# A change to a kernel

A Trainium2 kernel in raw Bass. Each change is traced through the code before it is run; then its result is given, and at the end why.

## The inputs

From the reference program:

~~~python
kernel_name = 'mk_seq_postln_d1_jaxref_r8_635b28'
~~~

The reference program's inputs, by name, type and shape:

~~~text
L0_attn_hidden_states: float32 [4, 256, 512]
L0_attn_in_proj_w: float32 [18560, 512]
L0_attn_conv_w: float32 [10240, 1, 4]
L0_attn_conv_b: float32 [10240]
L0_attn_dt_bias: float32 [128]
L0_attn_A_log: float32 [128]
L0_attn_D: float32 [128]
L0_attn_norm_w: float32 [8192]
L0_attn_out_proj_w: float32 [512, 8192]
L0_ffn_gate_wq: int32 [1376, 512]
L0_ffn_gate_scale: float32 [1376]
L0_ffn_up_wq: int32 [1376, 512]
L0_ffn_up_scale: float32 [1376]
L0_ffn_down_wq: int32 [512, 1376]
L0_ffn_down_scale: float32 [512]
~~~

## The kernel

This version passes the check below. Parts that the changes do not touch are left out, as marked.

~~~python
from contextlib import ExitStack
import numpy as np
import concourse.bass as bass
from concourse import mybir
P = 128
F32, F32R, BF16, I32 = mybir.dt.float32, mybir.dt.float32r, mybir.dt.bfloat16, mybir.dt.int32
ALU = mybir.AluOpType
ACT = mybir.ActivationFunctionType
AX = mybir.AxisListType
BATCH, L, HID = 4, 256, 512
TOK = BATCH * L
NH, HD, NG, NST = 128, 64, 8, 128
DIN = NH * HD
TAPS = 4
EPS = 1e-5
KC = HID // P
TT = TOK // P
NBLK = DIN // P
GB = NBLK // NG
HALF = TOK // 2
# ... lines 21 to 29 left out
def build(nc, hid_t, hid_n, dt_pack, bc_pack, in_pack, out_pack, gu_pack, down_pack, ffn_scale,
# ... lines 31 to 33 left out
    with ExitStack() as ctx:
        def sb(name, shape, dt=F32):
            return ctx.enter_context(nc.sbuf_tensor(name, shape, dt))
        def sem(name):
            return ctx.enter_context(nc.semaphore(name))
        x_hi = sb("x_hi", [P, KC, TOK])
        x_lo = sb("x_lo", [P, KC, TOK])
        w_raw = sb("w_raw", [P, 2, 1034])
        w_hi = sb("w_hi", [P, 2, 1024])
        w_lo = sb("w_lo", [P, 2, 1024])
        wo_raw = sb("wo_raw", [P, 2, 514])
        wo_hi = sb("wo_hi", [P, GB, HID])
        wo_lo = sb("wo_lo", [P, GB, HID])
        prm = sb("prm", [P, 2, 10])
        work = sb("work", [P, (GB + 4) * TOK])
        y_sb = work[:, 0:GB * TOK].rearrange("p (k t) -> p k t", k=GB)
# ... lines 50 to 53 left out
        dt_relu, dt_e, dt_l, dt_t = (work[:, (3 + i) * TOK:(4 + i) * TOK] for i in range(4))
        yt_hi = sb("yt_hi", [P, 2, 4, P])
        yt_lo = sb("yt_lo", [P, 2, 4, P])
# ... lines 57 to 62 left out
        xc = sb("xc", [P, 2, HALF])
# ... lines 64 to 68 left out
        scan_ones = sq[:, 0:L // P, :].rearrange("p a b -> p (a b)")
# ... lines 70 to 83 left out
        ip = ctx.enter_context(nc.psum_tensor("ip", [P, 2, 512], F32))
        tr = ctx.enter_context(nc.psum_tensor("tr", [P, 2, 512], F32))
        df = ctx.enter_context(nc.psum_tensor("df", [P, 2, 512], F32))
        yp = ctx.enter_context(nc.psum_tensor("yp", [P, 2, 512], F32))
        SS = 448
        x_in, c_in, acc_in, g_in = [sem(f"x_in{c}") for c in range(KC)], sem("c_in"), sem("acc_in"), sem("g_in")
        raw_in = [sem("raw_in_even"), sem("raw_in_odd")]
        wo_in = [sem("wo_in_even"), sem("wo_in_odd")]
# ... lines 92 to 94 left out
        pool_const, x_hi_done, x_lo_done = sem("pool_const"), sem("x_hi_done"), sem("x_lo_done")
        w_hi_done, w_lo_done, prm_done = sem("w_hi_done"), sem("w_lo_done"), sem("prm_done")
        wo_scaled = sem("wo_scaled")
        wo_hi_done, wo_lo_done = sem("wo_hi_done"), sem("wo_lo_done")
        ip_done, ip_free = sem("ip_done"), sem("ip_free")
        dt_pool = sem("dt_pool")
        dt_act, dt_dve, dt_ready, parts_done = sem("dt_act"), sem("dt_dve"), sem("dt_ready"), sem("parts_done")
# ... lines 102 to 106 left out
        y_free, y_mul = sem("y_free"), sem("y_mul")
        yhi_done, ylo_done, yt_used = sem("yhi_done"), sem("ylo_done"), sem("yt_used")
        sq_done, red_done, ss_done, ms_done, inv_done = (sem(n) for n in ("sq_done", "red_done", "ss_done", "ms_done", "inv_done"))
        out_done, out_free = sem("out_done"), sem("out_free")
# ... lines 111 to 114 left out
        f_raw_in, fd_raw_in = [sem("f_raw_in_even"), sem("f_raw_in_odd")], [sem("fd_raw_in_even"), sem("fd_raw_in_odd")]
        f_hi, f_lo, fd_hi, fd_lo = sem("f_hi"), sem("f_lo"), sem("fd_hi"), sem("fd_lo")
        fg_done, fu_done, fg_evac, fh_done = sem("fg_done"), sem("fu_done"), sem("fg_evac"), sem("fh_done")
        h_hi, h_lo, h_used, fo_done, fo_free, fo_step = (sem(n) for n in ("h_hi", "h_lo", "h_used", "fo_done", "fo_free", "fo_step"))
# ... lines 119 to 124 stand in the diff
        def _(sp):
            sp.dma_start(w_raw[:, 0, 0:HID], dt_pack[:, 0:HID]).then_inc(raw_in[0], 16)
            for c in range(KC):
# ... lines 128 to 136 left out
            def raw_free(s):
                sp.wait_ge(w_lo_done, s - 1)
# ... lines 139 to 149 left out
            sp.wait_ge(x_lo_done, KC)
            sp.dma_start(acc[:, :, :], hid_n).then_inc(acc_in, 16)
            load_bc(3, 1)
            with sp.Fori(2, 4) as pair:
# ... lines 154 to 161 left out
            def load_out(k, par):
                sp.wait_ge(y_free, k * 2)
                sp.wait_ge(wo_lo_done, k * 2)
                sp.dma_start(wo_raw[:, par, :], out_pack[k]).then_inc(wo_in[par], 16)
# ... lines 166 to 169 left out
            sp.dma_start(wo_raw[:, 0, :], out_pack[0]).then_inc(wo_in[0], 16)
# ... lines 171 to 178 left out
            for par in range(2):
                sp.wait_ge(g_stored[par], 16 * NG // 2)
            sp.dma_start(g_sb[:, :, :], g_scratch[0]).then_inc(g_in, 16)
            def one(k, par, ahead=2):
                if ahead >= 2:
                    load_in(k + 2, 1 - par)
                if ahead >= 1:
                    load_out(k + 1, 1 - par)
                    for q in range(2):
                        sp.wait_ge(diff_done, k * 8 + 4 * (q + 1))
                        load_sv(k + 1, q)
            with sp.Fori(0, NG - 1) as g:
# ... lines 191 to 193 left out
                sp.wait_ge(m_done, (g + 1) * (8 * GB))
# ... lines 195 to 199 left out
            def load_gu(n, par):
                if isinstance(n, int) and n < 2:
                    sp.wait_ge(w_lo_done, NBLK + 9)
# ... lines 203 to 205 left out
            def load_down(n, par):
                if isinstance(n, int) and n == 0:
                    sp.wait_ge(wo_lo_done, 2 + 2 * NBLK)
                    sp.wait_ge(y_free, 2 + 2 * NBLK)
                    sp.wait_ge(wo_hi_done, NBLK)
# ... lines 211 to 219 left out
            with sp.Fori(1, LATE // 2) as pair:
# ... lines 221 to 226 left out
            sp.wait_ge(red_done, NG * TT + 1)
# ... lines 228 to 231 left out
            with sp.Fori(0, TT) as t:
# ... lines 233 to 235 left out
        def _(pool):
# ... lines 237 to 239 left out
            def split_lo(s, par, cols, taps):
                if taps:
                    pool.wait_ge(ip_free, (s - 1) * 4 - 2)
                pool.wait_ge(w_hi_done, s + 1)
                pool.tensor_tensor(r(w_lo[:, par, 0:cols]), w_raw[:, par, 0:cols], w_hi[:, par, 0:cols],
                                   ALU.subtract).then_inc(w_lo_done, 1)
                if taps:
                    pool.tensor_scalar(prm[:, par, 0:taps], w_raw[:, par, 1024:1024 + taps], 0.5, None,
                                       ALU.mult).then_inc(prm_done, 1)
# ... lines 249 to 253 left out
            def mask_g(g, par):
                m = mask[:, :].rearrange("p (a c) -> p a c", a=3)
                for b in range(BATCH):
                    pool.wait_ge(g_evac, g * 4 + (b + 3))
                    o = g_stage[:, par, b, :].rearrange("p (a c) -> p a c", a=3)
                    pool.tensor_tensor(o, o, m, ALU.mult).then_inc(g_masked, 1)
            pool.wait_ge(w_hi_done, 1)
            pool.tensor_tensor(r(w_lo[:, 0, 0:HID]), w_raw[:, 0, 0:HID], w_hi[:, 0, 0:HID],
                               ALU.subtract).then_inc(w_lo_done, 1)
            pool.sem_inc(prm_done, 1)
            pool.sem_inc(wo_lo_done, 2)
            pool.sem_inc(y_mul, FIRST)
            pool.wait_ge(w_hi_done, 2)
            pool.tensor_tensor(r(w_lo[:, 1, :]), w_raw[:, 1, 0:1024], w_hi[:, 1, :], ALU.subtract).then_inc(w_lo_done, 1)
# ... lines 268 to 275 stand in the diff
            pool.tensor_tensor(dt_l[:, :], dt_l[:, :], dt_relu[:, :], ALU.add).then_inc(dt_ready, 1)
            pool.wait_ge(dt_ready, 1)
            pool.tensor_scalar(dt_t[:, :], dt_l[:, :], rate[:, 0:1], -1.0, ALU.mult, ALU.mult).then_inc(dt_pool, 1)
            mask_g(0, 0)
            with pool.Fori(2, 4) as pair:
# ... lines 281 to 289 left out
            def inverse_roots(g, final=False):
                for t in range(TT):
                    pool.wait_ge(ms_done, g * TT + (t + 2))
                    pool.tensor_tensor(inv[:, t:t + 1], ms[:, t:t + 1], neg_half[:, t:t + 1],
                                       ALU.pow).then_inc(inv_done, 1)
                    if final:
                        inverse_std(t)
            def gated(k, q, par, kk, g):
                o = slice(q * HALF, (q + 1) * HALF)
                pool.wait_ge(ylo_done, g * (2 * TT) + 1)
                pool.wait_ge(ip_free, k * 4 + (37 + q))
                pool.wait_ge(y_free, k * 2 + (q + 3))
                pool.tensor_tensor(y_sb[:, bass.ds(kk, 1), o], x_act[:, par, o].unsqueeze(1),
                                   g_act[:, par, o].unsqueeze(1), ALU.mult).then_inc(y_mul, 1)
            def one(k, par, kk, g, ahead=True):
                pool.wait_ge(wo_hi_done, k + 1)
                pool.tensor_tensor(r(wo_lo[:, bass.ds(kk, 1), :]), wo_raw[:, par, 0:HID].unsqueeze(1),
                                   wo_hi[:, bass.ds(kk, 1), :], ALU.subtract).then_inc(wo_lo_done, 2)
                if ahead:
                    split_lo(k + 11, 1 - par, 1024, 5)
                gated(k, 0, par, kk, g)
                gated(k, 1, par, kk, g)
            with pool.Fori(0, NG - 1) as g:
                with pool.Fori(0, GB // 2) as pair:
                    for par in range(2):
                        one(g * GB + pair * 2 + par, par, pair * 2 + par, g)
                inverse_roots(g)
            with pool.Fori(0, GB // 2 - 1) as pair:
                for par in range(2):
                    one(pair * 2 + ((NG - 1) * GB + par), par, pair * 2 + par, NG - 1)
            for par in range(2):
                one(NBLK - 2 + par, par, GB - 2 + par, NG - 1, ahead=False)
            inverse_roots(NG - 1, final=True)
# ... lines 323 to 325 left out
        def _(act):
            act.sem_inc(exp_done, 2)
            act.sem_inc(g_evac, 2)
            act.sem_inc(fg_evac, FIRST)
            act.wait_ge(raw_in[0], 16)
            act.copy(r(w_hi[:, 0, 0:HID]), w_raw[:, 0, 0:HID]).then_inc(w_hi_done, 1)
            for c in range(KC):
                act.wait_ge(x_in[c], 16)
                act.copy(r(x_hi[:, c, :]), x_raw[:, c, :]).then_inc(x_hi_done, 1)
            def split_hi(s, par):
                act.wait_ge(raw_in[par], (s - par) * 8 + 16)
                act.wait_ge(ip_done, (s - 2) * 4 + 2)
                act.copy(r(w_hi[:, par, :]), w_raw[:, par, 0:1024]).then_inc(w_hi_done, 1)
            act.wait_ge(raw_in[1], 16)
            act.copy(r(w_hi[:, 1, :]), w_raw[:, 1, 0:1024]).then_inc(w_hi_done, 1)
            act.wait_ge(c_in, 16 * 8)
            act.activation(rate[:, :], dtp[:, 1:2], ACT.Exp).then_inc(dt_act, 1)
            for q in range(2):
                act.wait_ge(ip_done, q + 1)
                act.activation(dt_e[:, q * HALF:(q + 1) * HALF], ip[:, q, :], ACT.Abs,
                               bias=dtp[:, 0:1]).then_inc(dt_act, 1)
            act.wait_ge(dt_act, 3)
            act.activation(dt_e[:, :], dt_e[:, :], ACT.Exp, scale=-1.0).then_inc(dt_act, 1)
            act.wait_ge(dt_act, 4)
            act.activation(dt_l[:, :], dt_e[:, :], ACT.Ln, bias=ones[:, 0:1]).then_inc(dt_act, 1)
# ... lines 351 to 357 stand in the diff
                act.activation(dst, xc[:, buf, :], ACT.Tanh).then_inc(tanh_done, 1)
            def stage_g(g, par, first=False):
                for b in range(BATCH):
                    act.wait_ge(g_mm, g * 4 + (b + 1))
                    if b == 0 and not first:
                        act.wait_ge(g_stored[par], (g - par) * 8)
                    act.copy(g_stage[:, par, b, :], df[:, b % 2, 0:SC]).then_inc(g_evac, 1)
            def conv_bc(s, par, stage=0):
# ... lines 366 to 372 stand in the diff
                        i = j - 1
                        tanh(s * 4 + (i - 2), i % 2, x_act[:, i // 2, (i % 2) * HALF:(i % 2 + 1) * HALF])
            split_hi(2, 0)
            conv_bc(1, 1)
            split_hi(3, 1)
            conv_bc(2, 0, stage=1)
            split_hi(4, 0)
            conv_bc(3, 1, stage=1)
            with act.Fori(2, 4) as pair:
                for par in range(2):
                    split_hi(pair * 2 + (1 + par), 1 - par)
                    conv_bc(pair * 2 + par, par, stage=2)
            split_hi(9, 1)
            conv_bc(8, 0, stage=2)
            def gate_tanh(k, q, par):
                act.wait_ge(ip_done, k * 4 + (37 + q))
# ... lines 389 to 395 stand in the diff
            act.wait_ge(prm_done, 10)
            x_tap0(0, 0, 0)
            x_tap0(0, 1, 0)
# ... lines 399 to 403 left out
            def decay(k, b, heads=(0, 1)):
                act.wait_ge(diag_done, k * 4 + (b + 1))
                for h in heads:
# ... lines 407 to 413 stand in the diff
                act.activation(wo_raw[:, par, 0:HID], wo_raw[:, par, 0:HID], ACT.Copy,
                               scale=wo_raw[:, par, HID:HID + 1]).then_inc(wo_scaled, 1)
                if ahead:
                    act.wait_ge(prm_done, k + 11)
                    x_tap0(k + 1, 0, nxt)
                decay(k, 1)
                act.wait_ge(wo_scaled, k + 1)
                act.wait_ge(out_done, g * TT + 1)
                act.copy(r(wo_hi[:, bass.ds(kk, 1), :]), wo_raw[:, par, 0:HID].unsqueeze(1)).then_inc(wo_hi_done, 1)
                if ahead:
                    act.wait_ge(y_mul, k * 2 + 1)
                    x_tap0(k + 1, 1, nxt)
                    x_tanh(k + 1, 0, nxt)
                decay(k, 2)
                if ahead == 2:
                    split_hi(k + 11, nxt)
                if ahead:
                    gate_tanh(k + 1, 0, nxt)
                decay(k, 3, heads=(0,))
# ... lines 433 to 460 stand in the diff
                act.wait_ge(f_raw_in[par], (n - par) * 8 + 16)
                if isinstance(n, int) and n < 2:
                    act.wait_ge(ip_done, seq_of(NBLK + 9))
                else:
                    act.wait_ge(fu_done, n * 2 - 2)
                act.copy(r(w_hi[:, par, :]), w_raw[:, par, 0:1024].bitcast(I32)).then_inc(f_hi, 1)
            def turned_hi(t):
                act.wait_ge(xt_done, t + 1)
# ... lines 469 to 483 stand in the diff
                act.copy(r(dst), wo_raw[:, par, 0:HID].bitcast(I32)).then_inc(fd_hi, 1)
            def gate_out(n, q):
                act.wait_ge(fg_done, n * 2 + (q + 1))
                act.wait_ge(fh_done, n * 2 + (q + 1))
                act.copy(xc[:, 0, :], ip[:, 0, :]).then_inc(fg_evac, 1)
            turned_hi(TT - 2)
            turned_hi(TT - 1)
            act.wait_ge(out_done, NG * TT + 1)
            down_hi(0, 0, wo_hi[:, 0, :])
            down_hi(1, 1, wo_hi[:, 1, :])
            gate_out(0, 0)
            gate_out(0, 1)
            with act.Fori(1, LATE // 2) as pair:
                for par in range(2):
# ... lines 498 to 500 left out
                    down_hi(n, par, wo_hi[:, bass.ds(n, 1), :])
# ... lines 502 to 508 left out
            def h_split(t, c, par):
# ... lines 510 to 512 left out
                elif c == 2 or not (isinstance(t, int) and t == 0):
                    act.wait_ge(h_used, t * 2 + c // 2)
                act.copy(r(yt_hi[:, par, 0:nb, :]), h_sb[:, 4 * c:4 * c + nb, bass.ts(t, P)]).then_inc(h_hi, 1)
            act.wait_ge(fh_done, 2 * FB + 1)
            for c in range(2):
                h_split(0, c, c % 2)
            for n in range(LATE, FB):
                down_hi(n, n % 2, x_hi[:, n - LATE, 0:HID])
# ... lines 521 to 523 left out
            with act.Fori(1, TT // 2) as pair:
                for i in range(6):
                    h_split(pair * 2 + i // 3, i % 3, i % 2)
        @block.vector
# ... lines 528 to 534 stand in the diff
                dve.tensor_tensor(r(x_lo[:, c, :]), x_raw[:, c, :], x_hi[:, c, :], ALU.subtract).then_inc(x_lo_done, 1)
            dve.wait_ge(c_in, 16 * 8)
            for q in range(2):
                dve.wait_ge(ip_done, q + 1)
                dve.wait_ge(dt_act, q + 2)
                dve.tensor_scalar(dt_relu[:, q * HALF:(q + 1) * HALF], ip[:, q, :], dtp[:, 0:1], 0.0,
# ... lines 541 to 547 stand in the diff
                    dve.wait_ge(conv_done, c * 2 + (s - 1))
                dve.scalar_tensor_tensor(o[:, :, s:], i[:, :, :L - s], prm[:, par, col + 3 - s:col + 4 - s],
                                         o[:, :, s:], ALU.mult,
                                         ALU.add).then_inc(conv_done if s < TAPS - 1 else ip_free, 1)
            def taps(*unit):
                for s in range(1, TAPS):
                    tap(unit[0], s, *unit[1:])
            def silu(c, buf, dst):
                dve.wait_ge(tanh_done, c + 1)
                dve.scalar_tensor_tensor(dst, dst, 1.0, xc[:, buf, :], ALU.add, ALU.mult).then_inc(silu_done, 1)
# ... lines 558 to 564 stand in the diff
            conv_bc(1, 1)
            dve.wait_ge(dt_act, 4)
            dve.tensor_scalar(dt_t[:, :], dt_e[:, :], 1.0, 1.0, ALU.add, ALU.subtract).then_inc(dt_dve, 1)
            dve.wait_ge(dt_act, 5)
            dve.wait_ge(dt_dve, 1)
# ... lines 570 to 577 stand in the diff
            dve.wait_ge(pool_const, 2)
# ... lines 579 to 589 stand in the diff
            with dve.Fori(2, 4) as pair:
                for par in range(2):
# ... lines 592 to 600 stand in the diff
                dve.wait_ge(gtanh_done, k * 2 + (q + 1))
                o = g_act[:, par, q * HALF:(q + 1) * HALF]
                dve.scalar_tensor_tensor(o, o, 1.0, ip[:, q, :], ALU.add, ALU.mult).then_inc(ip_free, 1)
            def x_times_dt(k, q, par):
                dve.wait_ge(tr_done, k * 2 + (3 + q))
                o = xs[:, par, 4 * q:4 * q + 4, :].rearrange("p t (h d) -> p t h d", h=2)
                i = tr[:, q, :].rearrange("p (t h d) -> p t h d", t=4, h=2)
                d = dt_tok[:, 4 * q:4 * q + 4, bass.ds(k * 2, 2)].unsqueeze(3).broadcast_to([P, 4, 2, HD])
                dve.tensor_tensor(o, i, d, ALU.mult).then_inc(tr_free, 1)
# ... lines 610 to 613 left out
            gate(0, 0, 0)
            gate(0, 1, 0)
# ... lines 616 to 620 left out
            x_times_dt(0, 0, 0)
            x_times_dt(0, 1, 0)
            def score(k, b, h):
                u = 2 * b + h
                dve.wait_ge(exp_done, k * 8 + (u + 3))
                dve.scalar_tensor_tensor(m_sb[:, u % 4, :], m_sb[:, u % 4, :], 1.0, g_sb[:, b, :],
                                         ALU.min, ALU.mult).then_inc(m_done, 1)
            def y_skip(k, q, par):
                x = x_act[:, par, q * HALF:(q + 1) * HALF]
                dve.wait_ge(diag_done, k * 4 + (2 * q + 4))
                dve.scalar_tensor_tensor(x, x, wo_raw[:, par, HID + 1:HID + 2], yp[:, q, :],
                                         ALU.mult, ALU.add).then_inc(y_free, 1)
            def one(k, par, g, ahead=True, last=False):
                nxt = 1 - par
                dve.wait_ge(g_in, g * 16 + 16)
                score(k, 0, 0)
                score(k, 0, 1)
                for b in (1, 2):
                    if ahead:
                        x_tap(k + 1, b - 1, 1, nxt)
                        if b == 2:
                            x_silu(k + 1, 0, nxt)
                    score(k, b, 0)
                    if ahead:
                        x_tap(k + 1, b - 1, 2, nxt)
                    score(k, b, 1)
                    if ahead:
                        x_tap(k + 1, b - 1, 3, nxt)
# ... lines 649 to 665 stand in the diff
                    t, b0 = chunk_tile(c)
                    dve.wait_ge(yhi_done, g * (2 * TT) + (c + 1))
                    dve.tensor_tensor(r(yt_lo[:, c % 2, :, :]), y_sb[:, b0:b0 + 4, t * P:(t + 1) * P],
                                      yt_hi[:, c % 2, :, :], ALU.subtract).then_inc(ylo_done, 1)
                def sum_squares(t):
                    dve.wait_ge(sq_done, g * TT + (t + 1))
                    dve.wait_ge(ss_done, g * TT + (t + 1))
                    dve.tensor_reduce(red[:, :], sq[:, :, :].rearrange("p k t -> p t k"), AX.X,
# ... lines 674 to 680 stand in the diff
                    gu_lo(1, 1)
                for t in range(TT):
                    dve.wait_ge(ss_done, g * TT + (t + 2))
                    dve.tensor_scalar(ms[:, t:t + 1], df[:, 0, SS + t:SS + t + 1], 1.0 / (GB * P), 4 * EPS,
                                      ALU.mult, ALU.add).then_inc(ms_done, 1)
# ... lines 686 to 688 left out
                    dve.wait_ge(out_done, g * TT + (t + 2))
                    dve.wait_ge(inv_done, g * TT + (t + 1))
                    dve.scalar_tensor_tensor(acc[:, t, :], ip[:, t % 2, :], inv[:, t:t + 1], acc[:, t, :],
                                             ALU.mult, ALU.add).then_inc(out_free, 1)
# ... lines 693 to 699 stand in the diff
                        normalize(t)
            def moments(n):
                t = n % TT
# ... lines 703 to 707 left out
            def normalize(n):
                t = n % TT
                dve.wait_ge(ln_inv, n + 1)
                dve.tensor_scalar(acc[:, t, :], acc[:, t, :], mv[:, t, 0:1], std_inv[:, t:t + 1], ALU.subtract,
                                  ALU.mult).then_inc(normed, 1)
            def turned_lo(t):
                dve.wait_ge(xt_hi, t + 1)
                o = slice(t * P, (t + 1) * P)
                dve.tensor_tensor(r(x_lo[:, :, o]), tr[:, t % 2, :].rearrange("p (k t) -> p k t", k=KC),
                                  x_hi[:, :, o], ALU.subtract).then_inc(xt_lo, 1)
            def gu_lo(n, par):
                dve.wait_ge(f_hi, n + 1)
                dve.tensor_tensor(r(w_lo[:, par, :]), w_raw[:, par, 0:1024].bitcast(I32), w_hi[:, par, :],
                                  ALU.subtract).then_inc(f_lo, 1)
            dve.wait_ge(acc_in, 16)
            with dve.Fori(0, NG - 1) as g:
                with dve.Fori(0, GB // 2 - 1) as pair:
                    for par in range(2):
                        one(g * GB + pair * 2 + par, par, g)
                one(g * GB + (GB - 2), 0, g)
                one(g * GB + (GB - 1), 1, g, last=True)
                burst(g)
            with dve.Fori(0, GB // 2 - 1) as pair:
                for par in range(2):
                    one(pair * 2 + ((NG - 1) * GB + par), par, NG - 1)
            one(NBLK - 2, 0, NG - 1)
            one(NBLK - 1, 1, NG - 1, ahead=False, last=True)
            burst(NG - 1, final=True)
            def down_lo(n, par, dst, hi):
# ... lines 737 to 740 left out
                dve.tensor_tensor(r(dst), src, hi, ALU.subtract).then_inc(fd_lo, 1)
            def times_up(n, q):
                dve.wait_ge(fg_evac, n * 2 + (q + 2))
                dve.wait_ge(fu_done, n * 2 + (q + 1))
                dve.scalar_tensor_tensor(h_sb[:, bass.ds(n, 1), q * HALF:(q + 1) * HALF], ip[:, 1, :].unsqueeze(1),
                                         fsc[:, 0, bass.ds(n, 1)], xc[:, 0, :].unsqueeze(1), ALU.mult,
                                         ALU.mult).then_inc(fh_done, 1)
            dve.tensor_tensor(fsc[:, 0, :], fsc[:, 0, :], fsc[:, 1, :], ALU.mult).then_inc(fsc_done, 1)
            turned_lo(TT - 2)
            turned_lo(TT - 1)
            down_lo(0, 0, wo_lo[:, 0, :], wo_hi[:, 0, :])
            down_lo(1, 1, wo_lo[:, 1, :], wo_hi[:, 1, :])
# ... lines 753 to 755 left out
            with dve.Fori(1, LATE // 2) as pair:
                for par in range(2):
# ... lines 758 to 760 left out
                    down_lo(n, par, wo_lo[:, bass.ds(n, 1), :], wo_hi[:, bass.ds(n, 1), :])
# ... lines 762 to 768 left out
            def h_rest(t, c, par):
                nb = min(4, FB - 4 * c)
                dve.wait_ge(h_hi, t * 3 + (c + 1))
                dve.tensor_tensor(r(yt_lo[:, par, 0:nb, :]), h_sb[:, 4 * c:4 * c + nb, bass.ts(t, P)],
                                  yt_hi[:, par, 0:nb, :], ALU.subtract).then_inc(h_lo, 1)
            dve.wait_ge(fh_done, 2 * FB + 1)
            def finish(t, par):
# ... lines 776 to 778 left out
                dve.tensor_tensor(xc[:, 0, :], ip[:, par, :], dsc, ALU.mult).then_inc(fo_free, 1)
                dve.wait_ge(fo_free, t + 3)
                dve.tensor_tensor(a, a, xc[:, 0, :], ALU.add).then_inc(fo_step, 1)
# ... lines 782 to 784 left out
            dve.sem_inc(fo_free, 2)
            h_rest(0, 0, 0)
            h_rest(0, 1, 1)
            for n in range(LATE, FB):
                down_lo(n, n % 2, x_lo[:, n - LATE, 0:HID], x_hi[:, n - LATE, 0:HID])
# ... lines 790 to 794 left out
                finish(t, t % 2)
        @block.tensor
        def _(pe):
# ... lines 798 to 811 stand in the diff
            def unit(s, par, j):
# ... lines 813 to 824 stand in the diff
                    pe.wait_ge(g_evac, g * 4 + (b + 1))
                    pe.matmul(df[:, b % 2, 0:L], x_act[:, 0, b * L:b * L + P], x_act[:, 1, b * L:(b + 1) * L],
# ... lines 827 to 841 stand in the diff
                for t in range(4):
                    last = pe.transpose(tr[:, q, t * P:(t + 1) * P], dt_l[:, (4 * q + t) * P:(4 * q + t + 1) * P], ident[:, :])
                last.then_inc(tr_done, 1)
            def turn(k, q, par):
                pe.wait_ge(silu_done, k * 2 + (35 + q))
                pe.wait_ge(tr_free, k * 2 + (1 + q))
                for t in range(4):
                    last = pe.transpose(tr[:, q, t * P:(t + 1) * P], x_act[:, par, (4 * q + t) * P:(4 * q + t + 1) * P],
                                        ident[:, :])
                last.then_inc(tr_done, 1)
            turn(0, 0, 0)
            turn(0, 1, 0)
            pe.wait_ge(g_evac, 2 + NG * BATCH)
            def differences(k, b):
                if b % 2 == 0:
                    pe.wait_ge(sv_in[b // 2], k * 32 + 32)
                for h in range(2):
# ... lines 859 to 861 left out
                    pe.matmul(df[:, u % 2, 0:L], s[:, 0:P], v, start=True, stop=True)
                    pe.matmul(df[:, u % 2, L:SC], s[:, P:L], v[:, P:L], start=True, stop=True).then_inc(diff_done, 1)
            def scan(k, b, par):
                q, o = b // 2, (b % 2) * L
# ... lines 866 to 869 left out
                for j in range(2):
                    for h in range(2):
                        cols = slice(0, L) if j == 0 else slice(L, SC)
                        last = pe.matmul(yp[h * HD:(h + 1) * HD, q, o + j * P:o + L],
                                         xs[:, par, 2 * b + j, h * HD:(h + 1) * HD],
                                         m_sb[:, (2 * b + h) % 4, cols], start=(j == 0), stop=(j == 1),
                                         skip_group_check=True)
                last.then_inc(diag_done, 1)
            def one(k, par, g, ahead=True):
# ... lines 879 to 887 stand in the diff
                        if b >= 2:
                            turn(k + 1, b - 2, 1 - par)
                scan(k, BATCH - 1, par)
            def turn_normed(t):
                pe.wait_ge(normed, t + 1)
                if t >= 2:
                    pe.wait_ge(xt_lo, t - 1)
                for c in range(KC):
                    last = pe.transpose(tr[:, t % 2, c * P:(c + 1) * P], acc[:, t, c * P:(c + 1) * P], ident[:, :])
# ... lines 897 to 920 stand in the diff
                with pe.Fori(0, GB // 2) as pair:
                    for par in range(2):
                        one(g * GB + pair * 2 + par, par, g)
                burst(g, g * (4 * GB) + (4 * GB + 38))
            with pe.Fori(0, GB // 2 - 1) as pair:
                for par in range(2):
                    one(pair * 2 + ((NG - 1) * GB + par), par, NG - 1)
            one(NBLK - 2, 0, NG - 1)
            one(NBLK - 1, 1, NG - 1, ahead=False)
# ... lines 930 to 943 stand in the diff
            gate_up(FB - 1, 0)
            pe.wait_ge(fh_done, 2 * FB + 1)
            def down(t, half):
                pe.wait_ge(fo_free, t + 1)
                for c in range(3):
# ... lines 949 to 952 left out
                    for i in range(nb):
                        blk = 4 * c + i
                        for n in range(3):
                            y = yt_hi if n < 2 else yt_lo
                            if blk < LATE:
                                w = (wo_lo if n == 1 else wo_hi)[:, blk, :]
                            else:
                                w = (x_lo if n == 1 else x_hi)[:, blk - LATE, 0:HID]
                            last = pe.matmul(ip[:, half, :], r(y[:, par, i, :]), r(w), start=(blk == 0 and n == 0),
                                             stop=(blk == FB - 1 and n == 2))
                    if c < 2:
                        last.then_inc(h_used, 1)
                last.then_inc(fo_done, 1)
            with pe.Fori(0, TT // 2) as pair:
                for half in range(2):
                    down(pair * 2 + half, half)
def _difference_rows():
    s = np.zeros((P, L), np.float32)
    v = np.zeros((P, L), np.float32)
# ... lines 972 to 979 left out
def kernel(**inputs):
# ... lines 981 to 986 left out
    w = a["L0_attn_in_proj_w"].reshape(-1, P, KC, P)
    w = w.transpose(0, 3, 2, 1).reshape(-1, P, HID)
    conv = _np.concatenate([a["L0_attn_conv_w"][:, 0, :], a["L0_attn_conv_b"][:, None]], 1).reshape(-1, P, 5)
    nb = NBLK
    in_pack = _np.concatenate([w[nb:2 * nb], w[0:nb], conv[0:nb]], 2)
    bc_pack = _np.concatenate([w[2 * nb:2 * nb + NG], w[2 * nb + NG:2 * nb + 2 * NG],
                               conv[nb:nb + NG], conv[nb + NG:nb + 2 * NG]], 2)
    dt_pack = _np.concatenate([w[2 * nb + 2 * NG], a["L0_attn_dt_bias"][:, None], a["L0_attn_A_log"][:, None]], 1)
# ... lines 995 to 1030 left out
~~~

## The check

Each version is built for the chip and then run in the instruction-level simulator with its race detector on. The run must end, and the outputs must be finite and agree with the reference within bounds. A version can fail by a data race, a semaphore race, a deadlock, NaN or inf, wrong values, a read of memory that it has not written, or a refusal by the build. The simulator fills memory that was never written with NaN and refuses most reads of bytes that still belong to an earlier tile.

## Change 1, to the kernel above

~~~diff
--- before.py
+++ after.py
@@ -119,6 +119,8 @@
         block = ctx.enter_context(nc.Block())
         def r(ap):
             return ap.bitcast(F32R)
+        def bc_bank(j):
+            return (ip if j < 2 else yp)[:, j % 2, :]
         def chunk_tile(c):
             return c // 2, 4 * (c % 2)
         @block.sync
@@ -268,8 +270,8 @@
             pool.tensor_scalar(prm[:, 1, :], w_raw[:, 1, 1024:1034], 0.5, None, ALU.mult).then_inc(prm_done, 1)
             split_lo(2, 0, 1024, 10)
             split_lo(3, 1, 1024, 10)
-            pool.wait_ge(dt_dve, 4)
-            pool.tensor_tensor(dt_l[:, :], dt_l[:, :], dt_t[:, :], ALU.mult).then_inc(dt_pool, 1)
+            pool.wait_ge(dt_dve, 3)
+            pool.tensor_tensor(dt_l[:, :], dt_l[:, :], dt_t[:, :], ALU.divide).then_inc(dt_pool, 1)
             pool.wait_ge(dt_pool, 1)
             pool.tensor_tensor(dt_l[:, :], dt_l[:, :], dt_e[:, :], ALU.mult).then_inc(dt_pool, 1)
             pool.wait_ge(dt_pool, 2)
@@ -351,7 +353,7 @@
             def tap0(seq, c, bank, buf, col, par):
                 act.wait_ge(ip_done, seq + 1)
                 act.wait_ge(silu_done, c + 1)
-                act.activation(xc[:, buf, :], ip[:, bank, :], ACT.Identity, bias=prm[:, par, col + 4:col + 5],
+                act.activation(xc[:, buf, :], bank, ACT.Identity, bias=prm[:, par, col + 4:col + 5],
                                scale=prm[:, par, col + 3:col + 4]).then_inc(tap0_done, 1)
             def tanh(seq, buf, dst):
                 act.wait_ge(ip_free, seq + 1)
@@ -366,7 +368,7 @@
                 act.wait_ge(prm_done, s + 1)
                 for j in range(5):
                     if j < 4:
-                        tap0(s * 4 + (j - 2), s * 4 + (j - 4), j % 2, j % 2, 5 * (j // 2), par)
+                        tap0(s * 4 + (j - 2), s * 4 + (j - 4), bc_bank(j), j % 2, 5 * (j // 2), par)
                     if j == 1 and stage:
                         stage_g(s - 2, par, first=(stage == 1))
                     if j >= 1:
@@ -389,7 +391,7 @@
                 act.activation(g_act[:, par, q * HALF:(q + 1) * HALF], ip[:, q, :], ACT.Tanh,
                                scale=0.5).then_inc(gtanh_done, 1)
             def x_tap0(k, q, par):
-                tap0(k * 4 + (34 + q), k * 2 + (32 + q), q, q, 0, 1 - par)
+                tap0(k * 4 + (34 + q), k * 2 + (32 + q), ip[:, q, :], q, 0, 1 - par)
             def x_tanh(k, q, par):
                 tanh(k * 4 + (34 + q), q, x_act[:, par, q * HALF:(q + 1) * HALF])
             split_hi(10, 0)
@@ -407,7 +409,12 @@
                     u = 2 * b + h
                     act.wait_ge(diff_done, k * 8 + (u + 1))
                     act.activation(m_sb[:, u % 4, :], df[:, u % 2, 0:SC], ACT.Exp).then_inc(exp_done, 1)
-            def one(k, par, kk, g, ahead=2):
+            def y_hi(g, c):
+                t, b0 = chunk_tile(c)
+                act.wait_ge(y_mul, g * (2 * GB) + (2 * GB + (t >= TT // 2)))
+                act.wait_ge(yt_used if c % 2 == 0 else out_done, g * TT + (t + 1))
+                act.copy(r(yt_hi[:, c % 2, :, :]), y_sb[:, b0:b0 + 4, t * P:(t + 1) * P]).then_inc(yhi_done, 1)
+            def one(k, par, kk, g, ahead=2, last=False):
                 nxt = 1 - par
                 decay(k, 0)
                 act.wait_ge(wo_in[par], (k - par) * 8 + 16)
@@ -433,28 +440,24 @@
                 if ahead:
                     x_tanh(k + 1, 1, nxt)
                 decay(k, 3, heads=(1,))
+                if last:
+                    y_hi(g, 0)
+                    y_hi(g, 1)
                 if ahead:
                     gate_tanh(k + 1, 1, nxt)
             def burst(g, final=False):
-                def hi(c):
-                    t, b0 = chunk_tile(c)
-                    act.wait_ge(y_mul, g * (2 * GB) + (2 * GB + (t >= TT // 2)))
-                    act.wait_ge(yt_used if c % 2 == 0 else out_done, g * TT + (t + 1))
-                    act.copy(r(yt_hi[:, c % 2, :, :]), y_sb[:, b0:b0 + 4, t * P:(t + 1) * P]).then_inc(yhi_done, 1)
                 def square(t):
                     act.wait_ge(red_done, g * TT + (t + 1))
                     act.activation(sq[:, :, :], y_sb[:, :, t * P:(t + 1) * P], ACT.Square).then_inc(sq_done, 1)
-                hi(0)
-                hi(1)
                 square(0)
                 if final:
                     gu_hi(0, 0)
                     gu_hi(1, 1)
                 for t in range(TT):
                     if t + 1 < TT:
-                        hi(2 * t + 2)
+                        y_hi(g, 2 * t + 2)
                         square(t + 1)
-                        hi(2 * t + 3)
+                        y_hi(g, 2 * t + 3)
                     if final and t >= 2:
                         turned_hi(t - 2)
             def gu_hi(n, par):
@@ -469,15 +472,17 @@
                 act.copy(r(x_hi[:, :, t * P:(t + 1) * P]),
                          tr[:, t % 2, :].rearrange("p (k t) -> p k t", k=KC)).then_inc(xt_hi, 1)
             with act.Fori(0, NG - 1) as g:
-                with act.Fori(0, GB // 2) as pair:
+                with act.Fori(0, GB // 2 - 1) as pair:
                     for par in range(2):
                         one(g * GB + pair * 2 + par, par, pair * 2 + par, g)
+                one(g * GB + (GB - 2), 0, GB - 2, g)
+                one(g * GB + (GB - 1), 1, GB - 1, g, last=True)
                 burst(g)
             with act.Fori(0, GB // 2 - 1) as pair:
                 for par in range(2):
                     one(pair * 2 + ((NG - 1) * GB + par), par, pair * 2 + par, NG - 1)
             one(NBLK - 2, 0, GB - 2, NG - 1, ahead=1)
-            one(NBLK - 1, 1, GB - 1, NG - 1, ahead=0)
+            one(NBLK - 1, 1, GB - 1, NG - 1, ahead=0, last=True)
             burst(NG - 1, final=True)
             def down_hi(n, par, dst):
                 act.wait_ge(fd_raw_in[par], (n - par) * 8 + 16)
@@ -528,7 +533,8 @@
         def _(dve):
             dve.sem_inc(silu_done, 2)
             dve.sem_inc(y_free, 2)
-            for done in (ylo_done, ms_done, red_done, out_free, fh_done):
+            dve.sem_inc(out_free, 2)
+            for done in (ylo_done, ms_done, red_done, fh_done):
                 dve.sem_inc(done, FIRST)
             for c in range(KC):
                 dve.wait_ge(x_hi_done, c + 1)
@@ -541,7 +547,7 @@
                                   ALU.add, ALU.max).then_inc(ip_free, 1)
             def tap(c, s, bank, buf, col, par):
                 o = xc[:, buf, :].rearrange("p (b t) -> p b t", b=2)
-                i = ip[:, bank, :].rearrange("p (b t) -> p b t", b=2)
+                i = bank.rearrange("p (b t) -> p b t", b=2)
                 if s == 1:
                     dve.wait_ge(tap0_done, c + 1)
                 else:
@@ -558,7 +564,7 @@
             def conv_bc(s, par):
                 for j in range(5):
                     if j < 4:
-                        taps(s * 4 + (j - 4), j % 2, j % 2, 5 * (j // 2), par)
+                        taps(s * 4 + (j - 4), bc_bank(j), j % 2, 5 * (j // 2), par)
                     if j >= 1:
                         i = j - 1
                         silu(s * 4 + (i - 4), i % 2, x_act[:, i // 2, (i % 2) * HALF:(i % 2 + 1) * HALF])
@@ -570,8 +576,6 @@
             dve.scalar_tensor_tensor(dt_l[:, :], dt_t[:, :], 0.0, dt_l[:, :], ALU.is_equal, ALU.add).then_inc(dt_dve, 1)
             dve.wait_ge(dt_dve, 2)
             dve.scalar_tensor_tensor(dt_t[:, :], dt_t[:, :], 0.0, dt_t[:, :], ALU.is_equal, ALU.add).then_inc(dt_dve, 1)
-            dve.wait_ge(dt_dve, 3)
-            dve.reciprocal(dt_t[:, :], dt_t[:, :]).then_inc(dt_dve, 1)
             conv_bc(2, 0)
             conv_bc(3, 1)
             dve.wait_ge(dt_pool, 3)
@@ -579,11 +583,11 @@
             for b in range(BATCH):
                 dve.tensor_tensor_scan(dt_e[:, b * L:(b + 1) * L], scan_ones, dt_t[:, b * L:(b + 1) * L], 0.0,
                                        ALU.mult, ALU.add).then_inc(dt_dve, 1)
-            dve.wait_ge(dt_dve, 8)
+            dve.wait_ge(dt_dve, 7)
             dve.tensor_copy(cum_parts[:, 0, :], dt_e[:, :]).then_inc(parts_done, 1)
             dve.wait_ge(parts_done, 1)
             dve.tensor_tensor(dt_e[:, :], dt_e[:, :], cum_parts[:, 0, :], ALU.subtract).then_inc(dt_dve, 1)
-            dve.wait_ge(dt_dve, 9)
+            dve.wait_ge(dt_dve, 8)
             dve.tensor_copy(cum_parts[:, 1, :], dt_e[:, :]).then_inc(parts_done, 1)
             dve.wait_ge(parts_done, 2)
             dve.tensor_tensor(cum_parts[:, 2, :], dt_e[:, :], cum_parts[:, 1, :], ALU.subtract).then_inc(parts_done, 1)
@@ -592,9 +596,9 @@
                     conv_bc(pair * 2 + par, par)
             conv_bc(8, 0)
             def x_tap(k, q, s, par):
-                tap(k * 2 + (32 + q), s, q, q, 0, 1 - par)
+                tap(k * 2 + (32 + q), s, ip[:, q, :], q, 0, 1 - par)
             def x_taps(k, q, par):
-                taps(k * 2 + (32 + q), q, q, 0, 1 - par)
+                taps(k * 2 + (32 + q), ip[:, q, :], q, 0, 1 - par)
             def x_silu(k, q, par):
                 silu(k * 2 + (32 + q), q, x_act[:, par, q * HALF:(q + 1) * HALF])
             def gate(k, q, par):
@@ -649,17 +653,18 @@
                 if ahead:
                     x_times_dt(k + 1, 0, nxt)
                 score(k, 3, 0)
+                dve.wait_ge(wo_in[par], (k - par) * 8 + 16)
+                if last:
+                    y_skip(k, 0, par)
                 if ahead:
                     x_silu(k + 1, 1, nxt)
                 score(k, 3, 1)
                 if ahead:
                     gate(k + 1, 0, nxt)
-                dve.wait_ge(wo_in[par], (k - par) * 8 + 16)
-                y_skip(k, 0, par)
-                if ahead:
+                if not last:
+                    y_skip(k, 0, par)
                     gate(k + 1, 1, nxt)
                     x_times_dt(k + 1, 1, nxt)
-                if not last:
                     y_skip(k, 1, par)
             def burst(g, final=False):
                 def rest(c):
@@ -674,7 +679,11 @@
                                       ALU.add).then_inc(red_done, 1)
                 rest(0)
                 rest(1)
+                if not final:
+                    gate(g * GB + GB, 1, 0)
                 sum_squares(0)
+                if not final:
+                    x_times_dt(g * GB + GB, 1, 0)
                 y_skip(g * GB + (GB - 1), 1, 1)
                 if final:
                     gu_lo(0, 0)
@@ -693,7 +702,7 @@
                     if t + 1 < TT:
                         rest(2 * t + 3)
                     if final:
-                        dve.wait_ge(out_free, (NG - 1) * TT + (t + 2))
+                        dve.wait_ge(out_free, (NG - 1) * TT + (t + 3))
                         moments(t)
                         if t >= 2:
                             turned_lo(t - 2)
@@ -798,14 +807,12 @@
             pe.sem_inc(diag_done, 2)
             for done in (out_done, yt_used, ss_done):
                 pe.sem_inc(done, FIRST)
-            def project(par, part, q, bank, first=False):
+            def project(par, part, q, bank):
                 n = 0
                 for c in range(KC):
                     at = part * HID + c * P
-                    if first:
-                        pe.wait_ge(x_lo_done, c + 1)
                     for w, x in ((w_hi, x_hi), (w_hi, x_lo), (w_lo, x_hi)):
-                        last = pe.matmul(ip[:, bank, :], r(w[:, par, at:at + P]), r(x[:, c, q * HALF:(q + 1) * HALF]),
+                        last = pe.matmul(bank, r(w[:, par, at:at + P]), r(x[:, c, q * HALF:(q + 1) * HALF]),
                                          start=(n == 0), stop=(n == 3 * KC - 1))
                         n += 1
                 return last
@@ -813,12 +820,29 @@
                 if j == 0:
                     pe.wait_ge(w_lo_done, s + 1)
                 pe.wait_ge(ip_free, s * 4 + (j - 3))
-                project(par, j // 2, j % 2, j % 2).then_inc(ip_done, 1)
-            pe.wait_ge(w_lo_done, 1)
+                project(par, j // 2, j % 2, ip[:, j % 2, :]).then_inc(ip_done, 1)
+            def bc_unit(s, par, j):
+                if j == 0:
+                    pe.wait_ge(w_lo_done, s + 1)
+                pe.wait_ge(ip_free, s * 4 + (j - 5))
+                project(par, j // 2, j % 2, bc_bank(j)).then_inc(ip_done, 1)
             for q in range(2):
-                project(0, 0, q, q, first=(q == 0)).then_inc(ip_done, 1)
+                for i, (w, x) in enumerate(((w_hi, x_hi), (w_lo, x_hi), (w_hi, x_lo))):
+                    for c in range(KC):
+                        if q == 0 and i == 0:
+                            pe.wait_ge(x_hi_done, c + 1)
+                        if q == 0 and i == 1 and c == 0:
+                            pe.wait_ge(w_lo_done, 1)
+                        if q == 0 and i == 2:
+                            pe.wait_ge(x_lo_done, c + 1)
+                        last = pe.matmul(ip[:, q, :], r(w[:, 0, c * P:(c + 1) * P]), r(x[:, c, q * HALF:(q + 1) * HALF]),
+                                         start=(i == 0 and c == 0), stop=(i == 2 and c == KC - 1))
+                last.then_inc(ip_done, 1)
+            pe.wait_ge(w_lo_done, 2)
             for j in range(4):
-                unit(1, 1, j)
+                if j < 2:
+                    pe.wait_ge(ip_free, j + 1)
+                project(1, j // 2, j % 2, bc_bank(j)).then_inc(ip_done, 1)
             def group_scores(g):
                 pe.wait_ge(silu_done, g * 4 + 6)
                 for b in range(BATCH):
@@ -827,15 +851,17 @@
                               start=True, stop=True)
                     pe.matmul(df[:, b % 2, L:SC], x_act[:, 0, b * L + P:(b + 1) * L], x_act[:, 1, b * L + P:(b + 1) * L],
                               start=True, stop=True).then_inc(g_mm, 1)
-            def step(g, par):
-                unit(g + 2, par, 0)
-                unit(g + 2, par, 1)
+            def step(g, par, of):
+                of(g + 2, par, 0)
+                of(g + 2, par, 1)
                 group_scores(g)
-                unit(g + 2, par, 2)
-                unit(g + 2, par, 3)
-            with pe.Fori(0, NG // 2) as pair:
-                for par in range(2):
-                    step(pair * 2 + par, par)
+                of(g + 2, par, 2)
+                of(g + 2, par, 3)
+            with pe.Fori(0, NG // 2 - 1) as pair:
+                for par in range(2):
+                    step(pair * 2 + par, par, bc_unit)
+            step(NG - 2, 0, bc_unit)
+            step(NG - 1, 1, unit)
             pe.wait_ge(c_in, 16 * 8)
             pe.wait_ge(dt_ready, 1)
             for q in range(2):
@@ -879,9 +905,9 @@
                 pe.wait_ge(ms_done, g * TT + 1)
                 for b in range(BATCH):
                     differences(k, b)
-                    if b == 0:
-                        pe.wait_ge(out_free, g * TT + 1)
-                    else:
+                    if b < 2:
+                        pe.wait_ge(out_free, g * TT + (b + 1))
+                    if b > 0:
                         scan(k, b - 1, par)
                     if ahead:
                         unit(k + 10, par, b)
@@ -897,24 +923,30 @@
                 last.then_inc(xt_done, 1)
             def burst(g, read, final=False):
                 pe.wait_ge(wo_lo_done, g * (2 * GB) + (2 * GB + 2))
-                pe.wait_ge(ip_free, read)
                 for c in range(2 * TT):
                     t, b0 = chunk_tile(c)
-                    pe.wait_ge(ylo_done, g * (2 * TT) + (c + 2))
+                    if c == 0:
+                        pe.wait_ge(ip_free, read if final else read - 1)
+                        pe.wait_ge(yhi_done, g * (2 * TT) + 1)
+                    elif c == 2 and not final:
+                        pe.wait_ge(ip_free, read)
+                    if c > 0:
+                        pe.wait_ge(ylo_done, g * (2 * TT) + (c + 2))
                     if c % 2 == 0 and t >= 2:
-                        pe.wait_ge(out_free, g * TT + t)
+                        pe.wait_ge(out_free, g * TT + (t + 1))
                     if c % 2 == 1:
                         pe.wait_ge(red_done, g * TT + (t + 2))
                         pe.wait_ge(ms_done, g * TT + (t + 1))
                         pe.matmul(df[:, 0, SS + t:SS + t + 1], red[:, :], ones[:, 0:1], start=True,
                                   stop=True).then_inc(ss_done, 1)
-                    for i in range(4):
-                        for n, (y, w) in enumerate(((yt_hi, wo_hi), (yt_hi, wo_lo), (yt_lo, wo_hi))):
-                            last = pe.matmul(ip[:, t % 2, :], r(y[:, c % 2, i, :]), r(w[:, b0 + i, :]),
-                                             start=(c % 2 == 0 and i == 0 and n == 0),
-                                             stop=(c % 2 == 1 and i == 3 and n == 2))
-                            if i == 3 and n == 2:
-                                last.then_inc(yt_used if c % 2 == 0 else out_done, 1)
+                    parts = [(i, n) for n in range(3) for i in range(4)] if c == 0 else [(i, n) for i in range(4) for n in range(3)]
+                    for i, n in parts:
+                        if c == 0 and (i, n) == (0, 2):
+                            pe.wait_ge(ylo_done, g * (2 * TT) + 2)
+                        y, w = ((yt_hi, wo_hi), (yt_hi, wo_lo), (yt_lo, wo_hi))[n]
+                        last = pe.matmul(ip[:, t % 2, :], r(y[:, c % 2, i, :]), r(w[:, b0 + i, :]),
+                                         start=(c % 2 == 0 and (i, n) == (0, 0)), stop=(c % 2 == 1 and (i, n) == (3, 2)))
+                    last.then_inc(yt_used if c % 2 == 0 else out_done, 1)
                     if final and c % 2 == 1 and t >= 1:
                         turn_normed(t - 1)
             with pe.Fori(0, NG - 1) as g:
@@ -930,14 +962,14 @@
             burst(NG - 1, 34 + 4 * NBLK, final=True)
             turn_normed(TT - 1)
             pe.wait_ge(xt_lo, TT)
-            pe.wait_ge(out_free, NG * TT + 1)
+            pe.wait_ge(out_free, NG * TT + 2)
             def gate_up(n, par):
                 pe.wait_ge(f_lo, n + 1)
                 for q in range(2):
                     pe.wait_ge(fg_evac, n * 2 + (q + 1))
-                    project(par, 0, q, 0).then_inc(fg_done, 1)
+                    project(par, 0, q, ip[:, 0, :]).then_inc(fg_done, 1)
                     pe.wait_ge(fh_done, n * 2 + (q + 1))
-                    project(par, 1, q, 1).then_inc(fu_done, 1)
+                    project(par, 1, q, ip[:, 1, :]).then_inc(fu_done, 1)
             with pe.Fori(0, FB // 2) as pair:
                 for par in range(2):
                     gate_up(pair * 2 + par, par)
~~~

### Trace

1. The hunks, in order.
- `bc_bank(j)`: j=0,1 gives ip[0], ip[1]; j=2,3 gives yp[0], yp[1].
- Pool: waits `dt_dve` 3 instead of 4, and divides `dt_l` by `dt_t`.
- ACT `tap0`, `conv_bc`, `x_tap0`: bank passed as an AP.
- ACT `hi` becomes `y_hi`. Its c=0,1 move into the last `one`, before `gate_tanh(k + 1, 1, nxt)`. The loop is peeled.
- DVE: `out_free` starts at 2. `tap`, `conv_bc` and `x_tap` take banks. The reciprocal is gone, with `dt_dve` waits 7 and 8.
- DVE `one`/`burst`: `y_skip(k,0)` earlier when last; `gate(k+1,1)` and `x_times_dt(k+1,1)` move into the burst. `moments` waits t+3.
- PE: new start projections, `bc_unit`, `step(of)`, `out_free` waits for b<2, burst order and waits, the tail wait, and gate_up banks.

2. Softplus. DVE increments `dt_dve` at `tensor_scalar` (1), the `dt_l` fix (2) and the `dt_t` fix (3). Pool's wait at 3 covers both operands. Where `dt_t` is 0, 1 was added, so no division by zero arises. The result `dt_l / dt_t * dt_e` equals the former product with the reciprocal. Four scans take 3 to 7, the subtract makes 8, and the waits are 7 and 8. Pool's next write of `dt_t` follows the divide through `dt_pool` 1, `dt_pool` 2 and `dt_ready`. The Trainium skill does not say whether Pool takes a divide, but Pool already runs `ALU.pow`. That leaves a small build risk.

3. Start of PE. For q=0, i=0 the wait is `x_hi_done` c+1 and the operand is `w_hi[:, 0]`. Is w_hi ordered? ACT issues the w_hi copy before the first x_hi copy. The skill's TensorE page calls ACT's queue strict FIFO, and a semaphore attached to an engine instruction fires on completion (the PSUM page). So `x_hi_done` 1 follows the w_hi copy. This leans on in-order completion within ACT, a slight residual. i=1 waits `w_lo_done` 1 and i=2 waits `x_lo_done` c+1. Start is only at (0,0), stop at (2,3): 12 matmuls in one group per bank.

4. s=1 on PE. `w_lo_done` 2 implies w_hi[1], since Pool waited `w_hi_done` 2. j=0 waits `ip_free` 1 and j=1 waits 2: the DVE relu reads of ip[0] and ip[1], each of which waited ACT's Abs through `dt_act`. yp[0] and yp[1] have no printed earlier user.

5. `bc_unit`. Unit (s,j) has sequence 4s-2+j. The same bank was last used by (s-1,j), sequence 4s-6+j, free at 4s-5+j. The code waits `s * 4 + (j - 5)`, equal. For s=2, j=0: 3, which is tap 3 of sequence 2. For s=8, j=3: 30, sequence 29. ACT's `tap0` read precedes the DVE taps through `tap0_done`. ACT and DVE both form banks with `bc_bank(j)` and the same j, so the names match. The Fori(0,3) covers s=2..7, `step(NG-2)` s=8, `step(NG-1)` s=9 with `unit`. Unit (9,0) waits 33 and (9,3) waits 36, so all bc reads of yp (through `ip_free` 34) are over before any `scan`. `split_hi` and `split_lo` thresholds count sequences, unchanged. Closed.

6. `group_scores(g)` waits `silu_done` 4g+6, i.e. 2 + 4(g+1), the silus of s=g+1. At g=7 that is 34, after s=8. The two units before it, s=9 j=0,1, need `ip_free` 33 and 34, which the s=8 taps supply. ACT, with `stage_g` inside s=g+2 after tap0 j=1, gets those units before the scores. No cycle.

7. `out_free`, initial 2. After burst tile t of group g it is 8g+t+3. PE at t>=2 needs tile t-2: 8g+t+1, as written. `one` at b=0 needs tile 6 of the former group: 8g+1; b=1 needs tile 7: 8g+2. At g=0 the initial 2 meets both. Group 7's `moments(t)` needs 56+t+3, and the tail needs 66. All equal. Lines 686 to 688 and 776 to 778 are left out; nothing is claimed of them.

8. ACT's last `one`, k=8g+7. `y_hi(g,0)` waits `y_mul` 16g+16. With `FIRST` read as 1 (the `red_done` waits fit this), that is every multiply of the group but the last, so `gated(k,0)` is needed. That needs `gate(k,0)`, already done, and `y_skip(k,0)`. Could DVE be waiting on ACT's later `gate_tanh(k+1,1)`? DVE order is score(3,0), the `wo_in` wait, `y_skip(k,0)`, `x_silu`, score(3,1), `gate(k+1,0)`. None needs gtanh (k+1,1). `y_skip` waits `diag_done` 4k+4: initial 2 plus scans 0 and 1, which PE issues before `differences(k,3)`. Pool before `gated(k,0)` does `split_lo(k+11)`, waiting `ip_free` 4k+38 (gate(k,1), earlier) and `w_hi_done` from `split_hi`, which precedes y_hi in ACT. No cycle.

9. `load_out(k)` needs `y_free` 2k, i.e. skips through k-2, so DVE's earlier `wo_in` wait is no cycle either. With `ahead=False, last=True` at k=63, `y_skip(k,0)` still runs once, and the burst does (k,1). Skip order 0 then 1 holds in every case.

10. DVE burst: rest(0), rest(1), gate(k',1), sum_squares(0), x_times_dt(k',1), y_skip(k,1), k'=8g+8. Rests need `yhi_done` from y_hi 0 and 1. The gate needs `gate_tanh(k',1)`, right after them in ACT, and its projection (sequence 4k'+37), which PE issues in `one(k)` before its burst. sum_squares needs square(0), next in ACT. x_times_dt needs `turn(k',1)`, in PE's b=3. Each source precedes anything waiting on the DVE instruction. Middle trip g=3: k'=32, gate waits gtanh 66 = 2·33. Fine.

11. PE burst. read = 32g+70 = 4k'+38, the value after gate(k',1); read-1 is gate(k',0), the last reader of ip[0], and ACT's tanh of it came before. Tile 0 writes ip[0] while ACT and DVE may still read ip[1]: other bank. Tile 1 starts at c=2, waiting `read`. In group 7, 34+256=290 is gate(63,1). c=1 waits `red_done` 8g+2, sum_squares(0), which needs gate(k',1) but nothing of PE's c=1. No cycle.

12. c=0 operands: n=0,1 use yt_hi, covered by `yhi_done` 16g+1; n=2 uses yt_lo, covered by `ylo_done` 16g+2 before (0,2). wo_hi and wo_lo are covered by `wo_lo_done`. Start is on the group's first matmul, stop at c odd (3,2); `last` is (3,2) in both orders, so `yt_used` and `out_done` fire once per chunk, last. All twelve products remain.

13. Next group: unit(k'+10,0) waits `ip_free` 4k'+37 and unit 1 waits 4k'+38, the moved gate, issued by the burst. Pool's `gated(k',1)` waits 4k'+38 as well. The peeled ACT loop passes kk=6 and 7 as integers, a form the old tail already used.

14. Weighing: every changed threshold equals its recomputed count, and no wait cycle was found. The riskiest access is burst tile 0 writing ip[0] before gate(k',1) has run, closed by `pe.wait_ge(ip_free, read if final else read - 1)` and by tile 1's own wait on `read`. Residuals are the Pool divide, ordering w_hi by `x_hi_done`, and unseen lines. The forecast is that it passes.

Verdict before the run: it passes the check (chance of passing: 87 in 100).

### Result

The version was refused by the build.

~~~text
AssertionError: tensor_tensor on nc.gpsimd: divide with in0 dt.float32, in1 dt.float32 and out dt.float32 has no Pool-engine datapath: with a floating-point out the Pool engine runs only pow, or add, subtract and mult on floating-point inputs (neuron-cc: NCC_IBIR766 "the Pool engine only supports pow/add/subtract/mult for float TensorTensor", or NCC_IXCG966 / NCC_IXCG083 when in0 is a 32- or 64-bit integer); use nc.vector.tensor_tensor
  line 1059, in kernel: build(nc, *args)
  line 237, in build: @block.gpsimd
  line 274, in _: pool.tensor_tensor(dt_l[:, :], dt_l[:, :], dt_t[:, :], ALU.divide).then_inc(dt_pool, 1)
~~~

## Trying a fix

The message refuses line 274, `pool.tensor_tensor(dt_l[:, :], dt_l[:, :], dt_t[:, :], ALU.divide)`: with a floating-point output the Pool engine runs only pow, add, subtract and mult. Change 1 turned this multiply into a divide when it dropped the reciprocal. Step 2 left it as a small risk, but `ALU.pow` being legal there says nothing of divide. No other printed Pool line divides. A repair can put the one divide on another engine, and the message names `nc.vector.tensor_tensor`. DVE can issue it once `dt_dve` is 3. If it increments `dt_pool`, Pool's waits at 1 and 2, DVE's wait at 3 and the waits on `dt_dve` at 7 and 8 keep their counts. Restoring the reciprocal would undo the change's aim.

~~~diff
--- before.py
+++ after.py
@@ -271,6 +271,4 @@
             split_lo(2, 0, 1024, 10)
             split_lo(3, 1, 1024, 10)
-            pool.wait_ge(dt_dve, 3)
-            pool.tensor_tensor(dt_l[:, :], dt_l[:, :], dt_t[:, :], ALU.divide).then_inc(dt_pool, 1)
             pool.wait_ge(dt_pool, 1)
             pool.tensor_tensor(dt_l[:, :], dt_l[:, :], dt_e[:, :], ALU.mult).then_inc(dt_pool, 1)
@@ -577,4 +575,6 @@
             dve.wait_ge(dt_dve, 2)
             dve.scalar_tensor_tensor(dt_t[:, :], dt_t[:, :], 0.0, dt_t[:, :], ALU.is_equal, ALU.add).then_inc(dt_dve, 1)
+            dve.wait_ge(dt_dve, 3)
+            dve.tensor_tensor(dt_l[:, :], dt_l[:, :], dt_t[:, :], ALU.divide).then_inc(dt_pool, 1)
             conv_bc(2, 0)
             conv_bc(3, 1)
~~~

The divide now runs on DVE after both operands are complete, and Pool's multiply waits for `dt_pool` 1, which only this divide can supply, since Pool's own increments come later. Pool's rewrite of `dt_t` follows that wait too. New risks are a semaphore incremented by two engines and DVE's form of divide. The build stopped early, so a second fault may be hidden, such as `w_hi` ordered only through `x_hi_done`. A pass remains likely. Chance of passing: 80 in 100.

The patched version was refused by the build.

~~~text
DOES NOT COMPILE: (TensorTensor: I-2459)Source Kernel "kernel:"File "kernel.py",line 578 [INTERNAL_ERROR] [NCC_IXCG966] Instruction engine check failed (DVE)
 6# 0x0000562F1E03E59B in bin/walrus_driver
[cut]
~~~

### A second try, on top of the first

The first fault is gone. The first patch fell short, since its choice of DVE was wrong. Counted from the hunk headers, line 578 is now the moved `dve.tensor_tensor(..., ALU.divide)`, and NCC_IXCG966 refuses its engine, DVE. So neither engine takes this divide as a `tensor_tensor`. A repair needs the quotient from forms that already passed: `dve.reciprocal` on `dt_t`, then Pool's `ALU.mult`. The two lines that set out to save the reciprocal are the fault, so they go back. The reciprocal raises `dt_dve` to 4, so Pool waits at 4; four scans take it to 8 and the subtract to 9, so the waits at 7 and 8 become 8 and 9. The rest of the change stays.

~~~diff
--- before.py
+++ after.py
@@ -271,4 +271,6 @@
             split_lo(2, 0, 1024, 10)
             split_lo(3, 1, 1024, 10)
+            pool.wait_ge(dt_dve, 4)
+            pool.tensor_tensor(dt_l[:, :], dt_l[:, :], dt_t[:, :], ALU.mult).then_inc(dt_pool, 1)
             pool.wait_ge(dt_pool, 1)
             pool.tensor_tensor(dt_l[:, :], dt_l[:, :], dt_e[:, :], ALU.mult).then_inc(dt_pool, 1)
@@ -576,5 +578,5 @@
             dve.scalar_tensor_tensor(dt_t[:, :], dt_t[:, :], 0.0, dt_t[:, :], ALU.is_equal, ALU.add).then_inc(dt_dve, 1)
             dve.wait_ge(dt_dve, 3)
-            dve.tensor_tensor(dt_l[:, :], dt_l[:, :], dt_t[:, :], ALU.divide).then_inc(dt_pool, 1)
+            dve.reciprocal(dt_t[:, :], dt_t[:, :]).then_inc(dt_dve, 1)
             conv_bc(2, 0)
             conv_bc(3, 1)
@@ -584,9 +586,9 @@
                 dve.tensor_tensor_scan(dt_e[:, b * L:(b + 1) * L], scan_ones, dt_t[:, b * L:(b + 1) * L], 0.0,
                                        ALU.mult, ALU.add).then_inc(dt_dve, 1)
-            dve.wait_ge(dt_dve, 7)
+            dve.wait_ge(dt_dve, 8)
             dve.tensor_copy(cum_parts[:, 0, :], dt_e[:, :]).then_inc(parts_done, 1)
             dve.wait_ge(parts_done, 1)
             dve.tensor_tensor(dt_e[:, :], dt_e[:, :], cum_parts[:, 0, :], ALU.subtract).then_inc(dt_dve, 1)
-            dve.wait_ge(dt_dve, 8)
+            dve.wait_ge(dt_dve, 9)
             dve.tensor_copy(cum_parts[:, 1, :], dt_e[:, :]).then_inc(parts_done, 1)
             dve.wait_ge(parts_done, 2)
~~~

Softplus is again the sequence that passed in the starting kernel, with waits at 4, 8 and 9 matching the increments, and `dt_pool` is raised by Pool alone. No new instruction form is left in it. The remaining risk is a fault in the rest of change 1 that no run has reached: `w_hi` ordered through `x_hi_done`, the moved gate, or a left-out line that uses `yp` or `out_free`. The traced counts held, so a pass is likely. Chance of passing: 87 in 100.

The patched version passed the check.

The run confirms legal instructions for softplus and the counts 4, 8 and 9; the patched version was not run on a chip. The patch cures the fault and adds no needless order. It gives up the dropped reciprocal and Pool's start at `dt_dve` 3. The first try said that "Restoring the reciprocal would undo the change's aim"; that was one part, and the banks, burst order and `out_free` waits remain, passing together but not tested singly.

## Why change 1 failed

The rule that decides the case is in the messages. For float tensors, Pool's tensor_tensor has no divide, and the second build showed that the Vector form of the same `tensor_tensor` is refused too, although the first message had pointed to it. Being an ALU operation by name does not make divide legal on an engine in a given instruction. Before the change these lines were protected by the split into `dve.reciprocal` on `dt_t` and Pool's `ALU.mult`, with Pool waiting for `dt_dve` 4. The passing run bears that form out.

The trace in hindsight. Step 2 went wrong. It asked whether Pool takes a divide and closed with "but Pool already runs `ALU.pow`. That leaves a small build risk." One legal operation says nothing of another. The printed Pool code should have raised the weight: the floating tensor_tensor calls shown there use subtract, mult, add or pow, none divide, and the change swapped mult for divide on that engine. That pattern is a warning and no proof. Step 14 then ranked the burst's ip[0] write as the riskiest access and left the divide as a residual.

The first try repeated the slip on another engine: it followed the message's pointer to Vector and named DVE's form of divide only as a risk, though no printed Vector line had built a divide.

The counts of step 2 (3, then 7 and 8) are right for the failing version; the restored reciprocal makes them 4, 8 and 9. The patched version keeps the burst, the banks and the `out_free` waits of steps 3 to 13 unchanged, and also the ordering of w_hi by `x_hi_done` that step 3 called a slight residual. The findings of no cycle in steps 6, 8, 9 and 11 agree with the pass.

To carry over. When a change gives a tensor_tensor a new ALU operation, check that operation with its engine and dtypes by itself: float divide was refused on Pool and then on Vector, and a message's pointer to another engine is no proof. Reciprocal on Vector and mult on Pool is the form that the build accepted.
